# A change to a kernel

A Trainium2 kernel in raw Bass. Each change is traced through the code before it is run; then its result is given, and at the end why.

## The inputs

From the reference program:

~~~python
kernel_name = 'mk_seq_preln_d2_jaxref_r8_31c526'
~~~

The reference program's inputs, by name, type and shape:

~~~text
L0_attn_x: float32 [2, 1024, 128]
L0_attn_Wq: float32 [128, 128]
L0_attn_bq: float32 [128]
L0_attn_Wk: float32 [128, 128]
L0_attn_bk: float32 [128]
L0_attn_Wv: float32 [128, 128]
L0_attn_bv: float32 [128]
L0_attn_Wo: float32 [128, 128]
L0_attn_bo: float32 [128]
L0_ffn_w_gate: float32 [352, 128]
L0_ffn_w_up: float32 [352, 128]
L0_ffn_w_down: float32 [128, 352]
L1_attn_log_A: float32 [128, 32]
L1_attn_B_w: float32 [32, 128]
L1_attn_B_b: float32 [32]
L1_attn_C_w: float32 [32, 128]
L1_attn_C_b: float32 [32]
L1_attn_D_skip: float32 [128]
L1_attn_dt_w: float32 [128, 128]
L1_attn_dt_b: float32 [128]
L1_ffn_gate_w: float32 [128, 8]
L1_ffn_w1: float32 [8, 128, 512]
L1_ffn_b1: float32 [8, 512]
L1_ffn_w2: float32 [8, 512, 128]
L1_ffn_b2: float32 [8, 128]
~~~

## The kernel

This version passes the check below. Parts that the changes do not touch are left out, as marked.

~~~python
from contextlib import ExitStack
import numpy as np
import concourse.bass as bass
from concourse import mybir
F32 = mybir.dt.float32
BF16 = mybir.dt.bfloat16
U32 = mybir.dt.uint32
ALU = mybir.AluOpType
ACT = mybir.ActivationFunctionType
AX = mybir.AxisListType
P = 128
BATCH = 2
SEQ = 1024
TOKENS = BATCH * SEQ
D = 128
TILES = TOKENS // P
BANK = 512
CHUNKS = TOKENS // BANK
EPS = 1e-5
HEADS = 16
HD = D // HEADS
QUAD = 4
PASSES = BATCH * HEADS // QUAD
QC = QUAD * HD
KT = SEQ // P
PARTS = 3
PROD = PARTS * PARTS * HD
ROWS = 96
ATT_SCALE = 1.0 / float(np.sqrt(np.float32(HD)))
VW = 16
STEPS = 2 * KT
MAX_TILES = 2
SETS = 3
MIDS = [0.25, 0.75, 1.25, 1.75, 2.5, 3.5, 5.0]
JUMPS = [0.5, 0.5, 0.5, 0.5, 1.0, 1.0, 2.0]
FFN = 352
QB = 16
NSTATE = 32
EXPERTS = 8
HIDDEN = 512
HT = HIDDEN // P
WF = 6 * D + FFN
QMAX = 4 * FFN
STAGES = 4
def build_kernel(nc, i, out):
    ctx = ExitStack()
    def sb(name, shape, dt=F32, stack=ctx):
        return stack.enter_context(nc.sbuf_tensor(name, shape, dt))
    def sem(name):
        return ctx.enter_context(nc.semaphore(name))
    with ctx:
        ps = ctx.enter_context(nc.psum_tensor("ps", [P, 8, BANK], F32))
        x = sb("x", [P, TILES, D])
        xc = sb("xc", [P, TILES, D])
        sq = sb("sq", [P, TILES, D])
        xt = sb("xt", [P, TOKENS])
        ident = sb("ident", [P, P])
        stat = sb("stat", [P, 4, TILES])
        expo = sb("expo", [P, TILES])
        wf = sb("wf", [P, WF])
        wfq = sb("wfq", [P, WF])
        wgu_t = sb("wgu_t", [P, 2, FFN])
        wd_t = sb("wd_t", [P, 3, D])
        wdt = sb("wdt", [P, D])
        wbc = sb("wbc", [P, 2, D])
        cols = sb("cols", [P, 4])
# ... lines 67 to 74 left out
        b1t = sb("b1t", [P, (EXPERTS + 2) * HT])
        b1_now = sb("b1_now", [P, 2, HT])
        phase = ExitStack()
        def sb(name, shape, dt=F32):
# ... lines 79 to 100 stand in the diff
        o_sb = sb("o_sb", [P, 2, BANK])
        den = sb("den", [P, BATCH, HEADS * SEQ // P])
# ... lines 103 to 117 stand in the diff
        dtx = sb("dtx", [P, TOKENS])
        zt = sb("zt", [P, TOKENS])
        bc32 = sb("bc32", [P, 2, TOKENS])
        bcp = sb("bcp", [P, 2, TOKENS], BF16)
        abar = sb("abar", [P, 2, SEQ])
        dbx = sb("dbx", [P, 2, SEQ])
        hst = sb("hst", [P, 2, SEQ])
        cbr = sb("cbr", [P, 2, SEQ])
        hc = sb("hc", [P, 2, SEQ])
# ... lines 127 to 129 left out
        act_t = sb("act_t", [P, 2, HT, BANK])
# ... lines 131 to 139 left out
        q_dram = nc.dram_tensor("q_dram", (PASSES, 2, PARTS, QC, BANK), BF16, kind="Internal").ap()
        k_dram = nc.dram_tensor("k_dram", (PASSES, 2, PARTS, QC, BANK), BF16, kind="Internal").ap()
        o_dram = nc.dram_tensor("o_dram", (PASSES, P, SEQ), F32, kind="Internal").ap()
# ... lines 143 to 149 left out
        s_normed = sem("s_normed")
        s_turned = sem("s_turned")
        s_xt = sem("s_xt")
        s_v1 = sem("s_v1")
# ... lines 154 to 164 left out
        s_v_ps = sem("s_v_ps")
# ... lines 166 to 168 left out
        s_qk = [sem(f"s_qk{n}") for n in range(SETS)]
# ... lines 170 to 173 left out
        s_st = sem("s_st")
        s_exp = sem("s_exp")
        s_pv = sem("s_pv")
        s_o = sem("s_o")
# ... lines 178 to 182 left out
        s_ready = sem("s_ready")
        s_att = sem("s_att")
        s_y = sem("s_y")
        s_res = sem("s_res")
# ... lines 187 to 192 stand in the diff
        s_wft_ps = sem("s_wft_ps")
        s_wft = sem("s_wft")
        s_gu = sem("s_gu")
        s_silu = sem("s_silu")
        s_hid = sem("s_hid")
        s_ht_ps = sem("s_ht_ps")
# ... lines 199 to 243 left out
        def dve_step(ins):
            count["dve"] += 1
            ins.then_inc(s_v1, 1)
            nc.vector.wait_ge(s_v1, count["dve"])
# ... lines 248 to 251 left out
        def bc(ap2, n):
            return ap2.unsqueeze(2).to_broadcast([ap2.shape[0], ap2.shape[1], n])
        def norm_dve_a(k, h):
            a, b = h * TILES // 2, (h + 1) * TILES // 2
            dve_step(nc.vector.tensor_reduce(stat[:, 0, a:b], x[:, a:b, :], AX.X, ALU.add))
            dve_step(nc.vector.tensor_scalar(stat[:, 1, a:b], stat[:, 0, a:b], 1.0 / D, None, ALU.mult))
            if k:
                nc.vector.wait_ge(s_turned, 4 * k)
            nc.vector.tensor_tensor(xc[:, a:b, :], x[:, a:b, :], bc(stat[:, 1, a:b], D),
                                    ALU.subtract).then_inc(s_centred, 1)
        def norm_dve_b(k, h):
            a, b = h * TILES // 2, (h + 1) * TILES // 2
            u = 2 * k + h
            nc.vector.wait_ge(s_squared, u + 1)
            nc.vector.tensor_reduce(stat[:, 2, a:b], sq[:, a:b, :], AX.X, ALU.add).then_inc(s_var, 1)
            nc.vector.wait_ge(s_rstd, u + 1)
            nc.vector.wait_ge(s_centred, u + 1)
            nc.vector.tensor_tensor(xc[:, a:b, :], xc[:, a:b, :], bc(stat[:, 3, a:b], D),
                                    ALU.mult).then_inc(s_normed, 1)
        def norm_act(k, h):
            a, b = h * TILES // 2, (h + 1) * TILES // 2
            u = 2 * k + h
            nc.scalar.wait_ge(s_centred, u + 1)
            if k:
                nc.scalar.wait_ge(s_var, u - 1)
            if k == 2:
                nc.scalar.wait_ge(s_turned, 8)
            nc.scalar.activation(sq[:, a:b, :], xc[:, a:b, :], ACT.Square).then_inc(s_squared, 1)
        def norm_pool(k, h):
# ... lines 281 to 283 left out
            if k:
                nc.gpsimd.wait_ge(s_normed, u - 1)
            pool_step(nc.gpsimd.tensor_scalar(stat[:, 3, a:b], stat[:, 2, a:b], 1.0 / D, EPS, ALU.mult, ALU.add))
            nc.gpsimd.tensor_tensor(stat[:, 3, a:b], stat[:, 3, a:b], expo[:, a:b], ALU.pow).then_inc(s_rstd, 1)
        def turn_pe(k, g):
            if k == 1:
                nc.tensor.wait_ge(s_quant, 1 + g // 2 + 1)
            else:
                nc.tensor.wait_ge(s_normed, 2 * k + g // 2 + 1)
            if k:
                nc.tensor.wait_ge(s_xt, 4 * (k - 1) + g + 1)
            for j in range(4):
                mm = nc.tensor.transpose(ps[:, g, j * P:(j + 1) * P], (sq if k == 1 else xc)[:, 4 * g + j, :], ident[:])
            mm.then_inc(s_turned, 1)
        def turn_act(k, g):
            nc.scalar.wait_ge(s_turned, 4 * k + g + 1)
            if k == 1:
                nc.scalar.wait_ge(s_v_ps, 4)
            if k == 2:
                nc.scalar.wait_ge(s_gu, TILES)
# ... lines 304 to 328 stand in the diff
            w = dst.shape[1]
            a = fa[:, n % 2, 0:w]
            g = [fg[:, m, 0:w] for m in range(7)]
            nc.vector.wait_ge(s_qa, 2 * (n + 1))
            if n:
                nc.vector.wait_ge(s_quant, n)
            for m in range(7):
                ins = nc.vector.tensor_scalar(g[m], a, MIDS[m], JUMPS[m], ALU.is_gt, ALU.mult)
            dve_step(ins)
            for m in (0, 2, 4):
                ins = nc.vector.tensor_tensor(g[m], g[m], g[m + 1], ALU.add)
            dve_step(ins)
# ... lines 341 to 351 stand in the diff
        @block.sync
        def _(sp):
            xv = i["L0_attn_x"].rearrange("b (t p) c -> p (b t) c", p=P)
            for h in range(2):
                sp.dma_start(x[:, 8 * h:8 * h + 8, :], xv[:, 8 * h:8 * h + 8, :]).then_inc(s_x[h], 16)
            sp.dma_start(ident[:], i["ident"]).then_inc(s_const, 16)
# ... lines 358 to 362 left out
            sp.dma_start(cos[:], i["cos"]).then_inc(s_const, 16)
            sp.dma_start(sin[:], i["sin"]).then_inc(s_const, 16)
            for b, t in (("bv", bv_all), ("bo", bo_all)):
                sp.dma_start(t[:], i["L0_attn_" + b].rearrange("(o c) -> o c", o=1).to_broadcast([P, D])).then_inc(s_const, 16)
            sp.wait_ge(s_fill, 1)
            for n in range(SETS):
                for k, t in enumerate((qs[n], ks[n])):
                    sp.dma_start(t[PROD:ROWS].rearrange("n f (a h) t -> n (f a) (h t)", h=2), fill[:, k]).then_inc(s_set, 16)
            sp.wait_ge(s_wfz, 1)
            for n, w in enumerate(("gate", "up")):
                src = i["L0_ffn_w_" + w]
# ... lines 374 to 381 left out
            for n in range(4):
                rows = slice(NSTATE * n, NSTATE * (n + 1))
# ... lines 384 to 392 left out
            def store_parts(u):
                c, kind = divmod(u, 2)
                sp.wait_ge(s_part3, u + 1)
                dst = (q_dram, k_dram)[kind]
# ... lines 397 to 419 left out
            for n in range(CHUNKS):
                sp.wait_ge(s_parts_out[n], 16 * QUAD)
            sp.wait_ge(s_set, 16 * 2 * SETS)
            for p in range(SETS):
# ... lines 424 to 426 left out
            for n in range(CHUNKS):
                sp.wait_ge(s_parts_out[n], 16 * QUAD * 2)
            store_maxima(0, 0, 0)
            store_maxima(0, 0, 1)
            def one_pass(it, p, more, again=None):
                if more:
                    store_maxima(it + 1, (p + 1) % SETS, 0)
                store_out(it, 0)
                if again is not None:
                    sp.wait_ge(s_pv, STEPS * (it + 1))
                    load(again, p)
# ... lines 438 to 449 stand in the diff
                rows = o_dram[4 * b:4 * b + 4].rearrange("q (h r) t -> (q h) r t", r=32)
                sp.dma_start(den[:, b], rows[:, HD]).then_inc(s_od[b], 16)
                sp.dma_start(num[:, b * SEQ:(b + 1) * SEQ], rows[:, 0:HD]).then_inc(s_num, 16)
                sp.wait_ge(s_rden, b + 1)
                sp.dma_start(r_dram[b].rearrange("h (c t) -> (h c) t", c=P // HEADS), den[:, b]).then_inc(s_od[b], 16)
                sp.wait_ge(s_od[b], 32)
# ... lines 456 to 464 stand in the diff
                    sp.dma_start(w1[:, p], i["L1_ffn_w1"][bass.ds(e, 1)].rearrange("o c h -> c (o h)")).then_inc(s_w12[p], 16)
                    sp.dma_start(w2[:, p], i["L1_ffn_w2"][bass.ds(e, 1)].rearrange("o (t p) c -> p (o t) c", p=P)).then_inc(s_w12[p], 16)
                sp.wait_ge(s_skip, BATCH)
                sp.wait_ge(s_yt, 4)
                load_expert(0, 0)
                load_expert(1, 1)
                with sp.Fori(1, EXPERTS // 2) as r:
# ... lines 472 to 475 left out
            else:
                sp.wait_ge(s_res, 4 * STAGES)
# ... lines 478 to 481 left out
        def _(pool):
            nc.gpsimd.memset(fill[:, 0], 0.0)
# ... lines 484 to 496 left out
            for u in range(2 * CHUNKS):
# ... lines 498 to 501 left out
                nc.gpsimd.tensor_tensor(rest[:, b], rot[:, b, 2], parts[:, u % CHUNKS, 0], ALU.subtract).then_inc(s_rest, 1)
# ... lines 503 to 505 left out
            def values(it, p):
                nc.gpsimd.tensor_copy(vq[p][:, :, :, 0:HD], v[:, bass.ds(it, 1)].rearrange(
                    "p o k (h d) -> p (o k) h d", d=HD)).then_inc(s_vq, 1)
            pool.wait_ge(s_v, 4)
            for p in range(SETS):
                values(p, p)
            with pool.Fori(1, PASSES // SETS) as r:
                for p in range(SETS):
                    pool.wait_ge(s_pv, STEPS * (SETS * (r - 1) + p + 1))
                    values(SETS * r + p, p)
            for p in range(PASSES % SETS):
                pool.wait_ge(s_pv, STEPS * (SETS * (PASSES // SETS - 1) + p + 1))
# ... lines 518 to 525 stand in the diff
            norm_pool(2, 1)
            def outflow(b, n, slot):
                m = NSTATE * b + n
                pool.wait_ge(s_scan, m + 1)
# ... lines 530 to 532 left out
                nc.gpsimd.tensor_tensor(hc[:, slot], hst[:, slot], cbr[:, slot], ALU.mult).then_inc(s_hc, 1)
            for b in range(BATCH):
# ... lines 535 to 537 left out
                with pool.Fori(1 - b, NSTATE // 2) as k:
                    outflow(b, 2 * k, 0)
                    outflow(b, 2 * k + 1, 1)
            if STAGES < 4:
# ... lines 542 to 545 left out
        def _(act):
            for h in range(2):
                norm_act(0, h)
            act.wait_ge(s_wt_ps, 1)
            nc.scalar.activation(wt[:, 0:4, :], ps[:, 4, :], ACT.Copy).then_inc(s_wt, 1)
            nc.scalar.activation(wt[:, 4:6, :], ps[:, 5, 0:2 * D], ACT.Copy).then_inc(s_wt, 1)
            nc.scalar.activation(bperm[:], ps[:, 5, 2 * D:2 * D + 4].rearrange("p (n k) -> p n k", k=2), ACT.Copy).then_inc(s_wt, 1)
            def second_part(u):
                act.wait_ge(s_rest, u + 1)
                nc.scalar.activation(parts[:, u % CHUNKS, 1], rest[:, u % 2], ACT.Copy).then_inc(s_part2, 1)
            turn_act(0, 0)
            turn_act(0, 1)
            for u in range(2 * CHUNKS):
                b = u % 2
                act.wait_ge(s_rope, u + 1)
                if u >= CHUNKS:
                    act.wait_ge(s_parts_out[u % CHUNKS], 16 * QUAD)
                nc.scalar.activation(parts[:, u % CHUNKS, 0], rot[:, b, 2], ACT.Copy).then_inc(s_part1, 1)
                if u:
                    second_part(u - 1)
                if u == 2:
# ... lines 567 to 574 stand in the diff
                            act.wait_ge(s_pv, STEPS * it + s - 1)
                        act.wait_ge(s_st, 4 * STEPS * it + n + 1)
                        nc.scalar.activation(prob[:, n % 8], ps[:, 4 + (first + n) % 3], ACT.Exp,
                                             scale=ATT_SCALE).then_inc(s_exp, 1)
                    if s == KT:
                        evacuate(it, 0)
                evacuate(it, 1)
            def evacuate(it, half):
                act.wait_ge(s_pv, STEPS * it + KT * (half + 1))
                act.wait_ge(s_o_out[half], 16 * (it + 1))
                nc.scalar.activation(o_sb[:, half], ps[:, 7], ACT.Copy).then_inc(s_o, 1)
            for half in range(2):
                act.sem_inc(s_o_out[half], 16)
            with act.Fori(0, PASSES // SETS) as r:
# ... lines 589 to 610 stand in the diff
                    act.wait_ge(s_ht_ps, 3 * g + j + 1)
# ... lines 612 to 626 stand in the diff
            act.wait_ge(s_dtw_ps, 1)
# ... lines 628 to 634 stand in the diff
                turn_act(2, g)
            for c in range(CHUNKS):
                w = slice(c * BANK, (c + 1) * BANK)
                for n, dst in enumerate((zt[:, w], bc32[:, 0, w], bc32[:, 1, w])):
                    act.wait_ge(s_zps, 3 * c + n + 1)
                    nc.scalar.activation(dst, ps[:, 5 + n], ACT.Identity, bias=cols[:, n:n + 1]).then_inc(s_z, 1)
            for b in range(BATCH):
                w = slice(b * SEQ, (b + 1) * SEQ)
# ... lines 643 to 646 left out
                for n in range(2):
                    nc.scalar.activation(bcp[:, n, w], bc32[:, n, w], ACT.Copy).then_inc(s_bp, 1)
                act.wait_ge(s_u, b + 1)
                nc.scalar.activation(cbr[:, b], dtx[:, w], ACT.Ln).then_inc(s_ln, 1)
                for n in range(2):
                    act.wait_ge(s_rest3, 2 * b + n + 1)
                    nc.scalar.activation(bcp[64:P, n, w], bc32[64:P, n, w], ACT.Copy).then_inc(s_bp2, 1)
# ... lines 654 to 696 left out
        def _(dve):
# ... lines 698 to 707 left out
            for u in range(2 * CHUNKS):
                c, kind = divmod(u, 2)
                b = u % 2
                t0 = (c % 2) * BANK
# ... lines 712 to 716 left out
                ins = nc.vector.scalar_tensor_tensor(rot[:, b, 1], ps[:, 5 + 2 * b], bperm[:, 1, kind:kind + 1],
# ... lines 718 to 721 left out
            for g in range(4):
                b, k0 = divmod(4 * g, KT)
                dve.wait_ge(s_v_ps, g + 1)
                for j in range(4):
                    ins = nc.vector.tensor_tensor(v[:, 4 * b:4 * b + 4, k0 + j, :],
                                                  ps[:, g, j * P:(j + 1) * P].rearrange("p (q c) -> p q c", c=QC),
                                                  bv_all[:].rearrange("p (q c) -> p q c", c=QC), ALU.add)
                ins.then_inc(s_v, 1)
            def maxima(it):
                for half in range(2):
                    for n in range(16):
                        t = 16 * half + n
                        dve.wait_ge(s_score, 32 * it + t + 1)
                        nc.vector.tensor_reduce(nmax[:, half, n:n + 1], ps[:, 2 * (t % 2):2 * (t % 2) + 2, :],
                                                AX.XY, ALU.max, negate=True).then_inc(s_max, 1)
                    w = 2 * (2 * it + half)
                    dve.wait_ge(s_max, 32 * it + 16 * half + 16)
                    nc.vector.tensor_copy(nmax_p[:, 0:16], nmax[:, half]).then_inc(s_mstep, 1)
                    dve.wait_ge(s_mstep, w + 1)
                    nc.vector.tensor_tensor(nmax_p[:, 16:32], nmax[:, half], nmax_p[:, 0:16], ALU.subtract).then_inc(s_mstep, 1)
                    dve.wait_ge(s_mstep, w + 2)
# ... lines 743 to 803 stand in the diff
            for b in range(BATCH):
                w = slice(b * SEQ, (b + 1) * SEQ)
                dve.wait_ge(s_e, 2 * b + 2)
                nc.vector.tensor_scalar(dtx[:, w], dt[:, w], 1.0, None, ALU.add).then_inc(s_u, 1)
# ... lines 808 to 811 left out
                dve_step(nc.vector.scalar_tensor_tensor(dt[:, w], dtx[:, w], 1.0, dt[:, w], ALU.subtract, ALU.subtract))
                dve.wait_ge(s_ln, b + 1)
                dve_step(nc.vector.tensor_tensor(dt[:, w], cbr[:, b], dt[:, w], ALU.subtract))
                nc.vector.scalar_tensor_tensor(dt[:, w], zt[:, w], 0.0, dt[:, w], ALU.max, ALU.add).then_inc(s_dt, 1)
# ... lines 816 to 819 left out
                nc.vector.tensor_tensor(dtx[:, w], dt[:, w], xt[:, w], ALU.mult).then_inc(s_dt, 1)
# ... lines 821 to 869 left out
            shape = [P, TILES, EXPERTS, EXPERTS]
# ... lines 871 to 887 left out
            for n in range(2):
                ins = nc.vector.tensor_tensor(is01[:, n], is01[:, n], bc(top[:, 4 + n], EXPERTS), ALU.mult)
# ... lines 890 to 902 left out
            with dve.Fori(0, EXPERTS // 2) as k:
                for u in range(2 * CHUNKS):
# ... lines 905 to 911 left out
                    for j in range(4):
                        t = 4 * (u % CHUNKS) + j
                        ins = nc.vector.scalar_tensor_tensor(x[:, t, :], ps[:, 4 + u % 2, j * D:(j + 1) * D],
# ... lines 915 to 919 left out
        def _(pe):
# ... lines 921 to 925 left out
            for n in range(2):
                mm = nc.tensor.matmul(ps[:, 5, 2 * D + 2 * n:2 * D + 2 * n + 2], perm[:, n], bqk[:], start=True, stop=True)
# ... lines 928 to 931 left out
            for u in range(2 * CHUNKS):
# ... lines 933 to 939 left out
                for n in range(2):
                    mm = nc.tensor.matmul(ps[:, 4 + 2 * (u % 2) + n], wt[:, 2 * kind + n, :],
                                          xt[:, c * BANK:(c + 1) * BANK], start=True, stop=True)
                mm.then_inc(s_proj, 1)
            for g in range(4):
                pe.wait_ge(s_xt, 4)
                for j in range(4):
                    t = 4 * g + j
                    mm = nc.tensor.matmul(ps[:, g, j * P:(j + 1) * P], xt[:, t * P:(t + 1) * P], wt[:, 4, :],
                                          start=True, stop=True)
                mm.then_inc(s_v_ps, 1)
            def score_half(it, p, t, kk):
                half, h, q = t // 16, t % 16 // 4, t % 4
                if kk == 0 and not (isinstance(it, int) and it == 0 and t < 2):
                    pe.wait_ge(s_max, 32 * it + t - 1)
                mm = nc.tensor.matmul(ps[:, 2 * (t % 2) + kk], qs[p][:, half, h, q * P:(q + 1) * P],
# ... lines 956 to 963 stand in the diff
                    if more and s == 0:
                        pe.wait_ge(s_qk[(p + 1) % SETS], LOADS * loads)
                    todo = [(MAX_TILES * s + n // 2, n % 2) for n in range(2 * MAX_TILES)] if more else []
                    for j in range(QUAD):
                        n = 4 * s + j
                        if n >= 3:
                            pe.wait_ge(s_exp, 4 * STEPS * it + n - 2)
                        nc.tensor.matmul(ps[:, 4 + (first + n) % 3], ks[p][:, kt // 4, j, kt % 4 * P:(kt % 4 + 1) * P],
                                         qs[p][:, half, j, :], start=True, stop=True).then_inc(s_st, 1)
                        for t, kk in todo[len(todo) * j // 4:len(todo) * (j + 1) // 4]:
                            score_half(it + 1, (p + 1) % SETS, t, kk)
                    if s >= 1:
                        products(it, p, s - 1)
                products(it, p, STEPS - 1)
            def products(it, p, s):
                half, kt = divmod(s, KT)
                if s == 0:
                    pe.wait_ge(s_vq, it + 1)
                if kt == 0:
                    pe.wait_ge(s_o, 2 * it + half + 1)
                pe.wait_ge(s_exp, 4 * STEPS * it + 4 * s + 4)
                for j in range(QUAD):
                    mm = nc.tensor.matmul(ps[32 * j:32 * j + VW, 7], vq[p][:, kt, j, :], prob[:, (4 * s + j) % 8],
                                          start=(kt == 0), stop=(kt == KT - 1))
                mm.then_inc(s_pv, 1)
            pe.wait_ge(s_qk[0], LOADS)
            pe.wait_ge(s_v, 4)
            for t in range(32):
                score_half(0, 0, t, 0)
                score_half(0, 0, t, 1)
            with pe.Fori(0, PASSES // SETS) as r:
# ... lines 995 to 1038 stand in the diff
                        pe.wait_ge(s_ht, 3 * g - 3 + j + 1)
                    for t in range(4):
# ... lines 1041 to 1055 stand in the diff
            pe.wait_ge(s_ht, 12)
            nc.tensor.transpose(ps[:, 4, 0:D], wdt[:], ident[:])
            for n in range(2):
                nc.tensor.transpose(ps[:, 4, (n + 1) * D:(n + 2) * D], wbc[:, n], ident[:])
            nc.tensor.transpose(ps[:, 4, 3 * D:3 * D + EXPERTS * HT], b1r[:],
                                ident[0:EXPERTS * HT, 0:EXPERTS * HT]).then_inc(s_dtw_ps, 1)
            for g in range(4):
                turn_pe(2, g)
            pe.wait_ge(s_dtw, 2)
            pe.wait_ge(s_res, 8)
            for c in range(CHUNKS):
                pe.wait_ge(s_xt, 8 + c + 1)
                for n in range(3):
                    if c:
                        pe.wait_ge(s_z, 3 * (c - 1) + n + 1)
                    nc.tensor.matmul(ps[:, 5 + n], ssm_t[:, n], xt[:, c * BANK:(c + 1) * BANK],
                                     start=True, stop=True).then_inc(s_zps, 1)
            def rows(b, n, slot):
                m = NSTATE * b + n
                first = isinstance(m, int) and m < 2
# ... lines 1076 to 1078 left out
                for k in range(2):
                    mm = nc.tensor.matmul(ps[:, 2 * slot + k], pick, bcp[:, 0, b * SEQ + k * BANK:b * SEQ + (k + 1) * BANK],
# ... lines 1081 to 1084 left out
                for k in range(2):
                    mm = nc.tensor.matmul(ps[:, 4 + k], pick, bcp[:, 1, b * SEQ + k * BANK:b * SEQ + (k + 1) * BANK],
                                          start=True, stop=True)
                mm.then_inc(s_cb, 1)
            def total(b, n, slot):
                m = NSTATE * b + n
                first = isinstance(n, int) and n == 0
# ... lines 1092 to 1095 left out
                for k in range(2):
                    mm = nc.tensor.matmul(ps[:, 6 + k], ident[:], hc[:, slot, k * BANK:(k + 1) * BANK], start=first, stop=last)
# ... lines 1098 to 1116 left out
            for g in range(4):
                pe.wait_ge(s_skip, g // 2 + 1)
                for j in range(4):
                    t = 4 * g + j
                    mm = nc.tensor.transpose(ps[:, g, j * P:(j + 1) * P], zt[:, t * P:(t + 1) * P], ident[:])
# ... lines 1122 to 1127 left out
            for t in range(TILES):
                pe.wait_ge(s_xt, 12 + t // 4 + 1)
                mm = nc.tensor.matmul(ps[:, 4, t * EXPERTS:(t + 1) * EXPERTS], xt[:, t * P:(t + 1) * P], wgate[:],
# ... lines 1131 to 1133 left out
            for t in range(TILES):
                mm = nc.tensor.transpose(ps[0:EXPERTS, t // 4, (t % 4) * P:(t % 4 + 1) * P], comb[:, t, :], ident[:])
            mm.then_inc(s_combt_ps, 1)
            pe.wait_ge(s_combt, 1)
            for t in range(TILES):
                mm = nc.tensor.matmul(ps[:, 4 + t // 4, (t % 4) * D:(t % 4 + 1) * D], comb_t[:, t * P:(t + 1) * P], b2[:],
# ... lines 1140 to 1153 left out
            def second_product(k, u):
# ... lines 1155 to 1158 left out
                for j in range(4):
                    for h in range(HT):
                        mm = nc.tensor.matmul(ps[:, 4 + u % 2, j * D:(j + 1) * D], act_t[:, u % 2, h, j * P:(j + 1) * P],
# ... lines 1162 to 1170 left out
def constants():
# ... lines 1172 to 1184 left out
    return {
# ... lines 1186 to 1189 left out
        "cos": np.tile(np.cos(ang), (HEADS, 1)).astype(f32)[order],
        "sin": np.tile(np.sin(ang) * sign, (HEADS, 1)).astype(f32)[order],
# ... lines 1192 to 1205 left out
~~~

## The check

Each version is built for the chip and then run in the instruction-level simulator with its race detector on. The run must end, and the outputs must be finite and agree with the reference within bounds. A version can fail by a data race, a semaphore race, a deadlock, NaN or inf, wrong values, a read of memory that it has not written, or a refusal by the build. The simulator fills memory that was never written with NaN and refuses most reads of bytes that still belong to an earlier tile.

## Change 1, to the kernel above

~~~diff
--- before.py
+++ after.py
@@ -79,22 +79,22 @@
             return phase.enter_context(nc.sbuf_tensor(name, shape, dt))
         w4 = sb("w4", [P, 4, D])
         perm = sb("perm", [P, 2, P])
+        cos = sb("cos", [P, SEQ])
+        sin = sb("sin", [P, SEQ])
+        rot = sb("rot", [P, 2, 3, BANK])
+        rest = sb("rest", [P, 2, BANK])
+        parts = sb("parts", [P, CHUNKS, PARTS, BANK], BF16)
+        stacks = [[sb(f"{w}{n}", [ROWS, 2, QUAD, BANK], BF16) for w in ("qs", "ks")] for n in reversed(range(SETS))][::-1]
+        qs, ks = ([pair[n] for pair in stacks] for n in range(2))
+        fill = sb("fill", [4 * (ROWS - PROD), 2, 2 * BANK], BF16)
+        prob = sb("prob", [P, 8, BANK])
+        vq = [sb(f"vq{n}", [P, KT, QUAD, VW]) for n in range(SETS)]
+        v = sb("v", [P, PASSES, KT, QC])
         wt = sb("wt", [P, 6, D])
         bqk = sb("bqk", [P, 2])
         bperm = sb("bperm", [P, 2, 2])
-        cos = sb("cos", [P, SEQ])
-        sin = sb("sin", [P, SEQ])
         bv_all = sb("bv_all", [P, D])
         bo_all = sb("bo_all", [P, D])
-        rot = sb("rot", [P, 2, 3, BANK])
-        rest = sb("rest", [P, 2, BANK])
-        parts = sb("parts", [P, CHUNKS, PARTS, BANK], BF16)
-        v = sb("v", [P, PASSES, KT, QC])
-        qs = [sb(f"qs{n}", [ROWS, 2, QUAD, BANK], BF16) for n in range(SETS)]
-        ks = [sb(f"ks{n}", [ROWS, 2, QUAD, BANK], BF16) for n in range(SETS)]
-        vq = [sb(f"vq{n}", [P, KT, QUAD, VW]) for n in range(SETS)]
-        fill = sb("fill", [4 * (ROWS - PROD), 2, 2 * BANK], BF16)
-        prob = sb("prob", [P, 8, BANK])
         nmax = sb("nmax", [P, 2, 16])
         nmax_p = sb("nmax_p", [P, 32], BF16)
         nmax_t = sb("nmax_t", [P, 2, 32], BF16)
@@ -103,15 +103,15 @@
         rden = sb("rden", [P, BATCH, SEQ])
         num = sb("num", [P, TOKENS])
         phase.close()
-        silu = sb("silu", [P, 2, FFN])
-        hid = sb("hid", [P, 2, 4 * FFN])
-        hid_q = sb("hid_q", [P, 2, 4 * FFN])
-        hid_t = sb("hid_t", [P, 3, BANK])
         fa = sb("fa", [P, 2, QMAX])
         fx = sb("fx", [P, 2, QMAX])
         fs = sb("fs", [P, 2, QMAX], BF16)
         fg = sb("fg", [P, 7, QMAX], BF16)
         fblk = sb("fblk", [P, 2, 3, QMAX // QB])
+        silu = sb("silu", [P, 2, FFN])
+        hid = sb("hid", [P, 2, 4 * FFN])
+        hid_q = sb("hid_q", [P, 2, 4 * FFN])
+        hid_t = sb("hid_t", [P, 3, BANK])
         phase.close()
         a_neg = sb("a_neg", [P, NSTATE])
         dt = sb("dt", [P, TOKENS])
@@ -187,6 +187,8 @@
         s_out = sem("s_out")
         s_wf = sem("s_wf")
         s_wfz = sem("s_wfz")
+        s_blk = sem("s_blk")
+        s_ss = sem("s_ss")
         s_qx = sem("s_qx")
         s_qa = sem("s_qa")
         s_quant = sem("s_quant")
@@ -304,25 +306,37 @@
             if k == 3:
                 nc.scalar.wait_ge(s_skip, BATCH)
             nc.scalar.activation(xt[:, g * BANK:(g + 1) * BANK], ps[:, g, :], ACT.Copy).then_inc(s_xt, 1)
+        X_PIECE = (1, 3)
+        HID_PIECE = (2, 4, 5, 6)
+        def blocks(ap):
+            return ap.rearrange("p (b k) -> p b k", k=QB)
+        def x_half(t, h):
+            return t[:, 8 * h:8 * h + 8, :].rearrange("p t c -> p (t c)")
         def quant_scale(n, src, ready=None):
             w = src.shape[1]
             blk = fblk[:, n % 2, :, 0:w // QB]
-            cols = src.rearrange("p (b k) -> p b k", k=QB)
             if ready:
                 nc.vector.wait_ge(*ready)
             if n >= 2:
                 nc.vector.wait_ge(s_quant, n - 1)
-            dve_step(nc.vector.tensor_reduce(blk[:, 0], cols, AX.X, ALU.max, apply_absolute_value=True))
+            dve_step(nc.vector.tensor_reduce(blk[:, 0], blocks(src), AX.X, ALU.max, apply_absolute_value=True))
             dve_step(nc.vector.tensor_scalar(blk[:, 1], blk[:, 0], 1.0 / 6.0, 1e-12, ALU.mult, ALU.max))
-            dve_step(nc.vector.reciprocal(blk[:, 2], blk[:, 1]))
+            nc.vector.reciprocal(blk[:, 2], blk[:, 1]).then_inc(s_blk, 1)
+        def quant_pool(n, src):
+            w = src.shape[1]
+            nc.gpsimd.wait_ge(s_blk, n + 1)
             if n >= 2:
-                nc.vector.wait_ge(s_qa, 2 * (n - 1))
-            nc.vector.tensor_tensor(fx[:, n % 2, 0:w].rearrange("p (b k) -> p b k", k=QB), cols,
-                                    bc(blk[:, 2], QB), ALU.mult).then_inc(s_qx, 1)
+                nc.gpsimd.wait_ge(s_quant, n - 1)
+            nc.gpsimd.tensor_tensor(blocks(fx[:, n % 2, 0:w]), blocks(src), bc(fblk[:, n % 2, 2, 0:w // QB], QB),
+                                    ALU.mult).then_inc(s_qx, 1)
+            nc.gpsimd.wait_ge(s_qa, 2 * (n + 1))
+            nc.gpsimd.tensor_tensor(blocks(fx[:, n % 2, 0:w]), blocks(fs[:, n % 2, 0:w]),
+                                    bc(fblk[:, n % 2, 1, 0:w // QB], QB), ALU.mult).then_inc(s_ss, 1)
         def quant_act(n, w):
             nc.scalar.wait_ge(s_qx, n + 1)
             if n >= 2:
                 nc.scalar.wait_ge(s_quant, n - 1)
+                nc.scalar.wait_ge(s_ss, n - 1)
             nc.scalar.activation(fa[:, n % 2, 0:w], fx[:, n % 2, 0:w], ACT.Abs).then_inc(s_qa, 1)
             nc.scalar.activation(fs[:, n % 2, 0:w], fx[:, n % 2, 0:w], ACT.Sign).then_inc(s_qa, 1)
         def quant_grid(n, dst, free=None):
@@ -341,11 +355,10 @@
             dve_step(nc.vector.tensor_tensor(g[0], g[0], g[2], ALU.add))
             dve_step(nc.vector.tensor_tensor(g[4], g[4], g[6], ALU.add))
             dve_step(nc.vector.tensor_tensor(g[0], g[0], g[4], ALU.add))
-            dve_step(nc.vector.tensor_tensor(g[0], g[0], fs[:, n % 2, 0:w], ALU.mult))
             if free:
                 nc.vector.wait_ge(*free)
-            nc.vector.tensor_tensor(dst.rearrange("p (b k) -> p b k", k=QB), g[0].rearrange("p (b k) -> p b k", k=QB),
-                                    bc(fblk[:, n % 2, 1, 0:w // QB], QB), ALU.mult).then_inc(s_quant, 1)
+            nc.vector.wait_ge(s_ss, n + 1)
+            nc.vector.tensor_tensor(dst, g[0], fx[:, n % 2, 0:w], ALU.mult).then_inc(s_quant, 1)
         N_CONST = 6 + 4 + 2
         N_W34 = 3 + 16 + 6
         LOADS = 16 * (2 * (PARTS + 1) + 1)
@@ -438,12 +451,6 @@
                 store_out(it, 1)
                 if more:
                     store_maxima(it + 1, (p + 1) % SETS, 1)
-            with sp.Fori(0, PASSES // SETS) as r:
-                for p in range(SETS):
-                    one_pass(SETS * r + p, p, True, (SETS * r + p + SETS) % PASSES)
-            one_pass(PASSES - 2, 0, True)
-            def sp_pass_7():
-                one_pass(PASSES - 1, 1, False)
             def load_out(b):
                 sp.wait_ge(s_o_out[0], 16 * (4 * b + 4 + 1))
                 sp.wait_ge(s_o_out[1], 16 * (4 * b + 4 + 1))
@@ -456,9 +463,12 @@
                 sp.dma_start(rden[:, b], r_dram[b].unsqueeze(1).to_broadcast([HEADS, HD, SEQ])).then_inc(s_num, 16)
                 sp.wait_ge(s_num, 32 * (b + 1))
                 sp.sem_inc(s_ready, 1)
+            with sp.Fori(0, PASSES // SETS) as r:
+                for p in range(SETS):
+                    one_pass(SETS * r + p, p, True, (SETS * r + p + SETS) % PASSES)
             load_out(0)
-            sp.wait_ge(s_qk[SETS - 1], LOADS * (PASSES // SETS + 1))
-            sp_pass_7()
+            one_pass(PASSES - 2, 0, True)
+            one_pass(PASSES - 1, 1, False)
             load_out(1)
             if STAGES == 4:
                 def load_expert(e, p):
@@ -518,8 +528,16 @@
                 values(PASSES - PASSES % SETS + p, p)
             if STAGES < 2:
                 return
+            hidden_slot = lambda g: hid[:, g % 2]
             norm_pool(1, 0)
+            pool.wait_ge(s_qk[SETS - 1], LOADS * (PASSES // SETS + 1))
+            quant_pool(0, wf[:])
+            quant_pool(1, x_half(xc, 0))
+            quant_pool(2, hidden_slot(0))
             norm_pool(1, 1)
+            quant_pool(3, x_half(xc, 1))
+            for g in range(1, 4):
+                quant_pool(HID_PIECE[g], hidden_slot(g))
             if STAGES < 3:
                 return
             norm_pool(2, 0)
@@ -567,8 +585,10 @@
                     turn_act(0, 2)
                     turn_act(0, 3)
             second_part(2 * CHUNKS - 1)
-            def one_pass(it, first):
+            def one_pass(it, first, between={}):
                 for s in range(STEPS):
+                    if s in between:
+                        between[s]()
                     for j in range(4):
                         n = 4 * s + j
                         if j == 0 and s >= 2:
@@ -589,22 +609,15 @@
                 for p in range(SETS):
                     one_pass(SETS * r + p, 4 * STEPS * p)
             one_pass(PASSES - 2, 0)
-            one_pass(PASSES - 1, 4 * STEPS)
-            if STAGES < 2:
-                return
-            norm_act(1, 0)
-            norm_act(1, 1)
-            quant_act(0, WF)
-            quant_act(1, TOKENS // 2)
-            act.wait_ge(s_wft_ps, 1)
-            nc.scalar.activation(wgu_t[:], ps[:, 4:6, 0:FFN], ACT.Copy).then_inc(s_wft, 1)
-            nc.scalar.activation(wd_t[:, 0:2], ps[:, 6, 0:2 * D].rearrange("p (t c) -> p t c", c=D), ACT.Copy).then_inc(s_wft, 1)
-            nc.scalar.activation(wd_t[0:FFN - 2 * P, 2], ps[0:FFN - 2 * P, 6, 2 * D:3 * D], ACT.Copy).then_inc(s_wft, 1)
-            turn_act(1, 0)
-            turn_act(1, 1)
-            quant_act(2, TOKENS // 2)
-            turn_act(1, 2)
-            turn_act(1, 3)
+            def turned_weights():
+                act.wait_ge(s_wft_ps, 1)
+                nc.scalar.activation(wgu_t[:], ps[:, 1:3, 0:FFN], ACT.Copy).then_inc(s_wft, 1)
+                nc.scalar.activation(wd_t[:, 0:2], ps[:, 3, 0:2 * D].rearrange("p (t c) -> p t c", c=D), ACT.Copy).then_inc(s_wft, 1)
+                nc.scalar.activation(wd_t[0:FFN - 2 * P, 2], ps[0:FFN - 2 * P, 3, 2 * D:3 * D], ACT.Copy).then_inc(s_wft, 1)
+            def turned_x(g, bank):
+                act.wait_ge(s_turned, 4 + g + 1)
+                act.wait_ge(s_v_ps, 4)
+                nc.scalar.activation(xt[:, g * BANK:(g + 1) * BANK], ps[:, bank, :], ACT.Copy).then_inc(s_xt, 1)
             def turned_hidden(g):
                 for j in range(3):
                     rows = min(P, FFN - j * P)
@@ -612,15 +625,36 @@
                     if g:
                         act.wait_ge(s_down, g)
                     nc.scalar.activation(hid_t[0:rows, j], ps[0:rows, 4 + j], ACT.Copy).then_inc(s_ht, 1)
-            for g in range(4):
-                for t in range(4 * g, 4 * g + 4):
+            def silus(t0, t1):
+                for t in range(t0, t1):
                     act.wait_ge(s_gu, t + 1)
                     if t >= 2:
                         act.wait_ge(s_hid, t - 1)
                     nc.scalar.activation(silu[:, t % 2], ps[:, 2 * (t % 2), 0:FFN], ACT.Silu).then_inc(s_silu, 1)
-                quant_act(3 + g, QMAX)
-                if g:
-                    turned_hidden(g - 1)
+            one_pass(PASSES - 1, 4 * STEPS, {
+                4: lambda: norm_act(1, 0),
+                7: lambda: quant_act(0, WF),
+                10: lambda: quant_act(1, TOKENS // 2),
+                13: turned_weights})
+            turned_x(0, 0)
+            turned_x(1, 1)
+            silus(0, 4)
+            quant_act(2, QMAX)
+            norm_act(1, 1)
+            silus(4, 6)
+            quant_act(3, TOKENS // 2)
+            silus(6, 8)
+            turned_hidden(0)
+            quant_act(4, QMAX)
+            turned_x(2, 4)
+            turned_x(3, 5)
+            silus(8, 14)
+            quant_act(5, QMAX)
+            silus(14, 16)
+            turned_hidden(1)
+            quant_act(6, QMAX)
+            norm_act(2, 0)
+            turned_hidden(2)
             turned_hidden(3)
             if STAGES < 3:
                 return
@@ -628,7 +662,6 @@
             nc.scalar.activation(ssm_t[:], ps[:, 4, 0:3 * D].rearrange("p (t c) -> p t c", c=D), ACT.Copy).then_inc(s_dtw, 1)
             nc.scalar.activation(b1t[:, 0:EXPERTS * HT], ps[:, 4, 3 * D:3 * D + EXPERTS * HT], ACT.Copy).then_inc(s_dtw, 1)
             nc.scalar.activation(sel_b[:], sel[:], ACT.Copy).then_inc(s_selb, 1)
-            norm_act(2, 0)
             norm_act(2, 1)
             nc.scalar.activation(a_neg[:], log_a[:], ACT.Exp).then_inc(s_a, 1)
             for g in range(4):
@@ -743,61 +776,70 @@
                     dve.wait_ge(s_nrow[half], 64 * it)
                     nc.vector.transpose(nmax_t[:, half, :], nmax_p[:]).then_inc(s_nmax, 1)
             maxima(0)
-            with dve.Fori(1, PASSES) as it:
+            with dve.Fori(1, PASSES - 1) as it:
                 maxima(it)
-            for b in range(BATCH):
-                w = slice(b * SEQ, (b + 1) * SEQ)
+            def inverse_denominators(b):
                 dve.wait_ge(s_od[b], 16)
                 nc.vector.reciprocal(den[:, b], den[:, b]).then_inc(s_rden, 1)
+            def attention_out(b):
+                w = slice(b * SEQ, (b + 1) * SEQ)
                 dve.wait_ge(s_ready, b + 1)
                 nc.vector.tensor_tensor(num[:, w], num[:, w], rden[:, b], ALU.mult).then_inc(s_att, 1)
-            for g in range(4):
-                dve_step(nc.vector.tensor_tensor(x[:, 4 * g:4 * g + 4, :], x[:, 4 * g:4 * g + 4, :],
-                                                 bo_all[:].unsqueeze(1).to_broadcast([P, 4, D]), ALU.add))
-                dve.wait_ge(s_y, g + 1)
-                nc.vector.tensor_tensor(x[:, 4 * g:4 * g + 4, :], x[:, 4 * g:4 * g + 4, :],
-                                        ps[:, g, :].rearrange("p (t c) -> p t c", c=D), ALU.add).then_inc(s_res, 1)
-            if STAGES < 2:
-                return
-            dve.wait_ge(s_res, 4)
+                for g in (2 * b, 2 * b + 1):
+                    dve_step(nc.vector.tensor_tensor(x[:, 4 * g:4 * g + 4, :], x[:, 4 * g:4 * g + 4, :],
+                                                     bo_all[:].unsqueeze(1).to_broadcast([P, 4, D]), ALU.add))
+                    dve.wait_ge(s_y, g + 1)
+                    nc.vector.tensor_tensor(x[:, 4 * g:4 * g + 4, :], x[:, 4 * g:4 * g + 4, :],
+                                            ps[:, 4 * b + g % 2, :].rearrange("p (t c) -> p t c", c=D), ALU.add).then_inc(s_res, 1)
+            inverse_denominators(0)
+            maxima(PASSES - 1)
+            attention_out(0)
+            dve.wait_ge(s_res, 2)
             norm_dve_a(1, 0)
-            norm_dve_a(1, 1)
+            dve.wait_ge(s_qk[SETS - 1], LOADS * (PASSES // SETS + 1))
             quant_scale(0, wf[:], (s_wf, 16 * 5))
             norm_dve_b(1, 0)
-            norm_dve_b(1, 1)
-            halves = [xc[:, 8 * h:8 * h + 8, :].rearrange("p t c -> p (t c)") for h in range(2)]
-            sq_halves = [sq[:, 8 * h:8 * h + 8, :].rearrange("p t c -> p (t c)") for h in range(2)]
-            quant_scale(1, halves[0], (s_normed, 3))
+            quant_scale(1, x_half(xc, 0), (s_normed, 3))
             quant_grid(0, wfq[:])
-            quant_scale(2, halves[1], (s_normed, 4))
-            quant_grid(1, sq_halves[0])
-            quant_grid(2, sq_halves[1])
+            quant_grid(1, x_half(sq, 0))
+            inverse_denominators(1)
             def hidden(g):
                 for t in range(4 * g, 4 * g + 4):
                     dve.wait_ge(s_silu, t + 1)
                     if g >= 2:
-                        dve.wait_ge(s_qx, 3 + g - 1)
+                        dve.wait_ge(s_qx, HID_PIECE[g - 2] + 1)
                     nc.vector.tensor_tensor(hid[:, g % 2, (t % 4) * FFN:(t % 4 + 1) * FFN], silu[:, t % 2],
                                             ps[:, 2 * (t % 2) + 1, 0:FFN], ALU.mult).then_inc(s_hid, 1)
-                quant_scale(3 + g, hid[:, g % 2], (s_hid, 4 * g + 4))
+                quant_scale(HID_PIECE[g], hid[:, g % 2], (s_hid, 4 * g + 4))
             def down(g):
                 dve.wait_ge(s_down, g + 1)
                 nc.vector.tensor_tensor(x[:, 4 * g:4 * g + 4, :], x[:, 4 * g:4 * g + 4, :],
                                         ps[:, 7].rearrange("p (t c) -> p t c", c=D), ALU.add).then_inc(s_res, 1)
             hidden(0)
-            for g in range(4):
-                if g < 3:
-                    hidden(g + 1)
-                quant_grid(3 + g, hid_q[:, g % 2], (s_ht_ps, 3 * (g - 1)) if g >= 2 else None)
-                if g:
-                    down(g - 1)
+            attention_out(1)
+            dve.wait_ge(s_res, 4)
+            norm_dve_a(1, 1)
+            norm_dve_b(1, 1)
+            quant_grid(2, hid_q[:, 0])
+            quant_scale(3, x_half(xc, 1), (s_normed, 4))
+            hidden(1)
+            quant_grid(3, x_half(sq, 1))
+            down(0)
+            quant_grid(4, hid_q[:, 1])
+            hidden(2)
+            hidden(3)
+            quant_grid(5, hid_q[:, 0], (s_ht_ps, 3))
+            down(1)
+            dve.wait_ge(s_res, 6)
+            norm_dve_a(2, 0)
+            quant_grid(6, hid_q[:, 1], (s_ht_ps, 6))
+            norm_dve_b(2, 0)
+            down(2)
             down(3)
             if STAGES < 3:
                 return
             dve.wait_ge(s_res, 8)
-            norm_dve_a(2, 0)
             norm_dve_a(2, 1)
-            norm_dve_b(2, 0)
             norm_dve_b(2, 1)
             dve.wait_ge(s_a, 1)
             nc.vector.tensor_scalar(a_neg[:], a_neg[:], -1.0, None, ALU.mult).then_inc(s_a, 1)
@@ -956,8 +998,10 @@
                                       ks[p][:, kk, h, :], start=True, stop=True)
                 if kk == 1:
                     mm.then_inc(s_score, 1)
-            def one_pass(it, p, first, more, loads=None):
+            def one_pass(it, p, first, more, loads=None, between={}):
                 for s in range(STEPS):
+                    if s in between:
+                        between[s]()
                     half, kt = divmod(s, KT)
                     if kt == 0:
                         pe.wait_ge(s_nrow[half], 64 * (it + 1))
@@ -995,44 +1039,43 @@
                 for p in range(SETS):
                     one_pass(SETS * r + p, p, 4 * STEPS * p, True, r + 1 + (p + 1) // SETS)
             one_pass(PASSES - 2, 0, 0, True, PASSES // SETS + 1)
-            one_pass(PASSES - 1, 1, 4 * STEPS, False)
-            for g in range(4):
-                pe.wait_ge(s_att, g // 2 + 1)
-                for j in range(4):
-                    t = 4 * g + j
-                    mm = nc.tensor.matmul(ps[:, g, j * P:(j + 1) * P], num[:, t * P:(t + 1) * P], wt[:, 5, :],
-                                          start=True, stop=True)
-                mm.then_inc(s_y, 1)
-            if STAGES < 2:
-                return
-            pe.wait_ge(s_quant, 1)
-            pe.wait_ge(s_exp, 4 * STEPS * PASSES)
-            for n in range(2):
+            def project_out(b):
+                pe.wait_ge(s_att, b + 1)
+                if b:
+                    pe.wait_ge(s_exp, 4 * STEPS * PASSES)
+                for g in (2 * b, 2 * b + 1):
+                    for j in range(4):
+                        t = 4 * g + j
+                        mm = nc.tensor.matmul(ps[:, 4 * b + g % 2, j * P:(j + 1) * P], num[:, t * P:(t + 1) * P], wt[:, 5, :],
+                                              start=True, stop=True)
+                    mm.then_inc(s_y, 1)
+            def turn_weights():
+                pe.wait_ge(s_quant, 1)
+                pe.wait_ge(s_res, 2)
+                for n in range(2):
+                    for j in range(3):
+                        rows = min(P, FFN - j * P)
+                        nc.tensor.transpose(ps[:, 1 + n, j * P:j * P + rows], wfq[0:rows, (3 * n + j) * D:(3 * n + j + 1) * D],
+                                            ident[0:rows, 0:rows])
                 for j in range(3):
                     rows = min(P, FFN - j * P)
-                    nc.tensor.transpose(ps[:, 4 + n, j * P:j * P + rows], wfq[0:rows, (3 * n + j) * D:(3 * n + j + 1) * D],
-                                        ident[0:rows, 0:rows])
-            for j in range(3):
-                rows = min(P, FFN - j * P)
-                mm = nc.tensor.transpose(ps[0:rows, 6, j * D:(j + 1) * D], wfq[:, 6 * D + j * P:6 * D + j * P + rows], ident[:])
-            mm.then_inc(s_wft_ps, 1)
-            for g in range(4):
-                turn_pe(1, g)
-            pe.wait_ge(s_wft, 3)
+                    mm = nc.tensor.transpose(ps[0:rows, 3, j * D:(j + 1) * D], wfq[:, 6 * D + j * P:6 * D + j * P + rows], ident[:])
+                mm.then_inc(s_wft_ps, 1)
+            def turn_x(g, bank):
+                for j in range(4):
+                    mm = nc.tensor.transpose(ps[:, bank, j * P:(j + 1) * P], sq[:, 4 * g + j, :], ident[:])
+                mm.then_inc(s_turned, 1)
             def gate_up(g):
                 for t in range(4 * g, 4 * g + 4):
-                    pe.wait_ge(s_xt, 4 + (4 if t < 2 else g + 1))
+                    pe.wait_ge(s_xt, 4 + (2 if g < 2 else g + 1))
                     if t >= 2:
                         pe.wait_ge(s_hid, t - 1)
                     for n in range(2):
                         mm = nc.tensor.matmul(ps[:, 2 * (t % 2) + n, 0:FFN], xt[:, t * P:(t + 1) * P], wgu_t[:, n, :],
                                               start=True, stop=True)
                     mm.then_inc(s_gu, 1)
-            gate_up(0)
-            for g in range(4):
-                if g < 3:
-                    gate_up(g + 1)
-                pe.wait_ge(s_quant, 4 + g)
+            def turn_hidden(g):
+                pe.wait_ge(s_quant, HID_PIECE[g] + 1)
                 for j in range(3):
                     rows = min(P, FFN - j * P)
                     if g:
@@ -1041,15 +1084,40 @@
                         mm = nc.tensor.transpose(ps[0:rows, 4 + j, t * P:(t + 1) * P],
                                                  hid_q[:, g % 2, t * FFN + j * P:t * FFN + j * P + rows], ident[:])
                     mm.then_inc(s_ht_ps, 1)
+            def down(g):
                 pe.wait_ge(s_ht, 3 * g + 3)
                 if g:
                     pe.wait_ge(s_res, 4 + g)
+                else:
+                    pe.wait_ge(s_o, 2 * PASSES + 1)
                 for t in range(4):
                     for j in range(3):
                         rows = min(P, FFN - j * P)
                         mm = nc.tensor.matmul(ps[:, 7, t * D:(t + 1) * D], hid_t[0:rows, j, t * P:(t + 1) * P],
                                               wd_t[0:rows, j, :], start=(j == 0), stop=(j == 2))
                 mm.then_inc(s_down, 1)
+            one_pass(PASSES - 1, 1, 4 * STEPS, False, between={1: lambda: project_out(0), 13: turn_weights})
+            pe.wait_ge(s_quant, 2)
+            turn_x(0, 0)
+            pe.wait_ge(s_wft, 3)
+            turn_x(1, 1)
+            gate_up(0)
+            project_out(1)
+            gate_up(1)
+            pe.wait_ge(s_res, 4)
+            turn_hidden(0)
+            down(0)
+            pe.wait_ge(s_quant, 4)
+            turn_x(2, 4)
+            turn_x(3, 5)
+            gate_up(2)
+            gate_up(3)
+            turn_hidden(1)
+            down(1)
+            turn_hidden(2)
+            down(2)
+            turn_hidden(3)
+            down(3)
             if STAGES < 3:
                 return
             pe.wait_ge(s_w34, 16 * N_W34)
~~~

### Trace

1. Inventory, in diff order.
   - Phase-one SBUF is reordered; `stacks` builds qs/ks.
   - Phase two puts fa, fx, fs, fg, fblk first, then silu, hid, hid_q, hid_t.
   - New semaphores: s_blk and s_ss.
   - The quantiser is split: DVE scales, Pool writes fx twice, ACT makes fa/fs, DVE makes the grid.
   - SP: `load_out(0)` moves before pass 6, and the SP wait on s_qk[2] goes.
   - Pool gains `quant_pool` 0..6.
   - ACT and PE take `between` hooks in pass 7, and later work is reordered.
   - DVE: maxima(7) is peeled and attention_out is split by batch.
   - Banks change: project_out uses 0,1 then 4,5; turned weights 1-3; turn_x 0,1,4,5.

2. Names. `reversed(range(3))` allocates n=2, 1, 0, and `[::-1]` makes stacks[0] the n=0 pair. The unpacked generator gives qs = the first members and ks = the second. The tile set is unchanged, so no space is added.

3. Byte map of phase one.
   - w4 0, perm 2048, cos 3072, sin 7168, rot 11264, rest 23552, parts 27648.
   - qs2 39936, ks2 48128, qs1 56320, ks1 64512, qs0 72704, ks0 80896.
   - fill 89088, prob 93184, vq 109568, v 115712, wt 123904, then bo_all, den, num.

   Byte map of phase two.
   - fa 0, fx 11264, fs 22528, fg 28160, fblk 47872 to 49984.
   - silu to 52800, hid to 64064, hid_q to 75328, hid_t to 81472.

   Work done during pass 7 (fa to fblk) covers only w4 through the start of ks2. prob, vq, wt and num are clear of all phase two.

4. Does anything still use set 2 then? Pass 7 uses p=1 and pass 6 uses p=0. Loads into set 2 are the initial one, pass 5's (at it=2) and a dummy `(5+3)%8=0` at it=5, so three, or 3*LOADS. `wait_ge(s_qk[SETS - 1], LOADS * (PASSES // SETS + 1))` is exactly 3*LOADS, the whole total. It stands on DVE before the first fblk write and on Pool before the first fx write. ACT reaches fa/fs only through s_qx. The dummy load itself follows `wait_ge(s_pv, STEPS * (it + 1))`, so PE reads of set 2 are finished. parts left under s_parts_out, which SP waits on before loading. The removed SP wait is therefore replaced where it matters.

5. hid covers qs1, which pass 7 reads. hidden(0) waits s_silu, ACT's silu waits s_gu, and gate_up(0) follows pass 7 on PE, whose matmuls complete in program order according to the Trainium skill's tensor-engine page. hid_q and hid_t come later still.

6. fx protocol, n=0. DVE increments s_blk to 1; Pool waits 1, writes fx, s_qx=1. ACT reads fx twice, s_qa=2; Pool waits 2 and overwrites fx with fs*scale, s_ss=1. DVE waits s_ss 1 and reads fx, s_quant=1.
   For n=2, Pool waits s_quant 1 before fx[0]; ACT waits s_quant 1 and s_ss 1 before fa[0]/fs[0]; quant_scale waits s_quant 1, which implies Pool finished with fblk[0].
   For n=6 the numbers are s_quant 5 and s_ss 5; grids 0..4 precede hidden(3) on DVE, so quant_scale(6) can go.
   The operands are SBUF with the same partitions on each Q7 core, and both fx writes have semaphores between them. Sign*scale, then grid, gives the old product.

7. Could the SP move deadlock? load_out(0) needs outputs 0..3 and s_rden 1. DVE gives s_rden after maxima(6), before maxima(7). SP finished store_maxima(6) inside pass 5, so PE can begin pass 6; nothing in load_out(0) awaits pass 6. maxima(7) needs only pass 6 scores. The cycle does not exist.

8. Pass 7 hooks.
   - PE at s=1 waits s_att 1, which DVE sets after maxima(7) has read banks 0-3; writing banks 0,1 is ordered.
   - DVE adds them, s_res=2, then norm_dve_a(1,0), s_centred=3.
   - ACT at s=4 waits 3. PE at s=1 did not need ACT's s=4.
   - ACT s=7 needs s_qx 1: Pool has passed norm_pool(1,0), fed by s_var. DVE issues quant_scale(0) before norm_dve_b, and Pool runs norm_pool first, so both progress.
   - ACT s=10 needs s_blk 2: quant_scale(1) precedes grid 0 on DVE.
   - PE s=13 waits s_quant 1 and s_res 2, then writes banks 1-3; ACT s=13 waits s_wft_ps. ACT's steps to 12 already had their scores.

9. After pass 7 on PE: turn_x(0,0) follows s_quant 2 and s_res 2; turn_x(1,1) follows s_wft 3. gate_up t=0 waits s_xt 6, so ACT has read banks 0,1. project_out(1) waits all 512 exps before banks 4,5. gate_up(1) t=6 waits s_hid 5, the first of hidden(1). Before it DVE does attention_out(1), norm (1,1), grid 2 and scale 3. ACT supplies quant_act(2), norm_act(1,1), silus 4,5 in order, and Pool runs quant_pool(2) before norm_pool(1,1); none needs gate t=6. It clears.

10. Middle. `wait_ge(s_res, 4)` frees banks 4,5, then turn_hidden(0) waits s_quant 3. down(0) waits s_ht 3 and s_o 17, that is 16 evacuations plus the initial credit implied by `s_o, 2 * it + half + 1`. turn_x(2,4), (3,5) follow s_quant 4 and that s_ht 3. gate_up(2), (3) wait s_xt 7 and 8, so turn_hidden(1) finds banks 4,5 read. ACT's quant_act(4) before turned_x(2) needs only hidden(1).

11. Tail. hidden(2) waits s_qx 3 and hidden(3) waits s_qx 5: right pieces for hid slots 0 and 1. ACT takes quant_act(5) before silus 14,15; Pool has s_blk 6 from hidden(2), so hidden(3) finishes. grid 5 waits s_ht_ps 3, grid 6 waits 6. down(1) on PE waits s_res 5; DVE down(1) gives 6, then norm_dve_a(2,0), which waits s_turned 8. ACT's norm_act(2,0) waits s_centred 5, issued before grid 6; turned_hidden(2) follows without need of norm_dve_b. PE down(2) and down(3) wait s_res 6 and 7.

12. sq and xc reuse. grid 1 overwrites sq half 0 after norm_dve_b(1,0) read it on the same queue, with waits between. norm_act(2,0) waits s_turned 8, so PE has read sq. xc half 0 is rewritten only after s_turned 8, behind s_quant 4, behind Pool's reads.

13. Phase three starts at byte 0 with a_neg over fa. ACT writes it after norm_act(2,1), hence s_centred 6, after all grids. turn_pe(2) writes banks 0-3 after s_normed 5, which follows hidden(3).

14. Weighing. No fault was found. The riskiest access is the pass-7 write of fg/fblk over set 2, closed by the 3*LOADS wait; next is project_out(0) into banks 0,1, closed by s_att after maxima(7). Left-out lines (the load body, norm_pool's s_var wait) are not judged. The forecast is a pass.

Verdict before the run: it passes the check (chance of passing: 86 in 100).

### Result

The version passed the check.

## Why change 1 passed

A near version failed with a data race:

~~~text
RaceCondition: Single-core race (core 0)
WRITE(fblk) without proper synchronization with prior op READ(qs1) which is PE instruction #1485, but this WRITE is only synchronized with PE instructions through #1476.
Prior Instruction I-5757 :  PE Matmult wait:S[s_exp]>=454 out=[dt.float32@ps_set+2048:[[4096, 128], [1, 512]]] in=[dt.bfloat16@qs1_set:[[4096, 96], [1, 512]], dt.bfloat16@ks1_set+256:[[4096, 96], [1, 128]]] start_tensor_calc=True stop_tensor_calc=True tile_size=(128, 128) tile_position=(0, 0)  update:S[s_st]++1
[cut]
~~~

From that version to this one:

~~~diff
--- before.py
+++ after.py
@@ -85,6 +85,6 @@
         rest = sb("rest", [P, 2, BANK])
         parts = sb("parts", [P, CHUNKS, PARTS, BANK], BF16)
-        qs = [sb(f"qs{n}", [ROWS, 2, QUAD, BANK], BF16) for n in reversed(range(SETS))][::-1]
-        ks = [sb(f"ks{n}", [ROWS, 2, QUAD, BANK], BF16) for n in reversed(range(SETS))][::-1]
+        stacks = [[sb(f"{w}{n}", [ROWS, 2, QUAD, BANK], BF16) for w in ("qs", "ks")] for n in reversed(range(SETS))][::-1]
+        qs, ks = ([pair[n] for pair in stacks] for n in range(2))
         fill = sb("fill", [4 * (ROWS - PROD), 2, 2 * BANK], BF16)
         prob = sb("prob", [P, 8, BANK])
~~~

The easiest place to break is work that starts on phase-two buffers while pass 7 still reads attention operands. `fblk` occupies bytes 47872 to 49984 of the overlaid region. With `stacks`, qs2 is at 39936, ks2 at 48128 and qs1 only at 56320, so `fblk` touches set 2 alone. Set 2's last reader is pass 5. DVE's `dve.wait_ge(s_qk[SETS - 1], LOADS * (PASSES // SETS + 1))` needs set 2's third load, which SP issues after `sp.wait_ge(s_pv, STEPS * (it + 1))` of pass 5.

The near version allocated all `qs` before all `ks`: qs2 39936, qs1 48128. There `fblk` overlapped qs1 from 48128 to 49984. Its message names WRITE(fblk) against a PE matmul reading `qs1_set` that waits `s_exp` 454. That is 448 + 8 - 2, so n = 8: step 2 of pass 7. The set-2 wait says nothing about set 1. The writer is likely `quant_scale(0)`: its `blk[:, 0]` takes 280 bytes, 47872 to 48152, the last 24 inside qs1. The message names only the buffer.

The deciding rule comes from the code and the message: overlaid buffers need order, such as a wait, covering the last readers and the last writers (loads included) of the bytes actually shared.

On a chip. No chip run of this version is shown, and a pass in the simulator leaves that open.

The trace in hindsight. The forecast was right. Steps 3 and 4 decided it: the byte map puts qs1 at 56320, above `fblk`'s end at 49984, and the 3*LOADS wait (3 × 144 = 432) covers set 2. The near version's message confirms that this order is what matters. Step 10's "initial credit" for `s_o` and step 4's reliance on the load body rest on left-out lines. The pass settles, for the simulator, the doubts about circular waits in steps 7 to 11.

To carry over. When work is moved ahead to overlap a phase whose SBUF it shares, add up the byte offsets of both allocation orders, and check for each overlapped buffer that the wait covers its own last readers and last writers, loads included.
